# A change to a kernel

A Trainium2 kernel in raw Bass. Each change is traced through the code before it is run; then its result is given, and at the end why.

## The inputs

The reference program's inputs, by name, type and shape:

~~~text
x: float32 [128, 64, 128]
ctx_768: float32 [128, 64, 96]
g_xattn: float32 [2]
g_ffn: float32 [2]
L0_xattn_Wq: float32 [128, 512]
L0_xattn_Wk: float32 [96, 512]
L0_xattn_Wv: float32 [96, 512]
L0_xattn_Wo: float32 [512, 128]
L0_xattn_bo: float32 [128]
L0_ffn_gate_query: float32 [16, 128]
L0_ffn_log_temp: float32 []
L0_ffn_w1: float32 [16, 128, 512]
L0_ffn_b1: float32 [16, 512]
L0_ffn_w2: float32 [16, 512, 128]
L0_ffn_b2: float32 [16, 128]
L1_xattn_Wq: float32 [128, 1024]
L1_xattn_Wk: float32 [96, 1024]
L1_xattn_Wv: float32 [96, 1024]
L1_xattn_Wo: float32 [1024, 128]
L1_xattn_bo: float32 [128]
L1_ffn_Wr: float32 [128, 8]
L1_ffn_br: float32 [8]
L1_ffn_W1: float32 [8, 128, 128]
L1_ffn_b1: float32 [8, 128]
L1_ffn_W2: float32 [8, 128, 128]
L1_ffn_b2: float32 [8, 128]
~~~

## The kernel

This version passes the check below. Parts that the changes do not touch are left out, as marked.

~~~python
from contextlib import ExitStack
import concourse.bass as bass
from concourse import mybir
F32 = mybir.dt.float32
F16 = mybir.dt.float16
U32 = mybir.dt.uint32
I32 = mybir.dt.int32
ALU = mybir.AluOpType
ACT = mybir.ActivationFunctionType
AX = mybir.AxisListType
P = 128
B, N, D, DC = 128, 64, 128, 96
NT = B * N // P
DH = 64
NE, CAP, DFF = 16, 32, 512
FT = DFF // P
ITERS = 6
# ... lines 18 to 20 left out
    def __init__(self, reg, mult, off):
        self.reg, self.mult, self.off = reg, mult, off
# ... lines 23 to 26 left out
    def div(self, g):
        return Step(self.reg, self.mult // g, self.off // g)
    def mod(self, m):
        assert self.reg is None or self.mult % m == 0
        return self.off % m
    def inside(self, n):
        return True if self.reg is not None else 0 <= self.off < n
    def upto(self, n):
        return self if self.reg is not None or self.off <= n else Step(None, 0, n)
    def times(self, k, add=0):
        if self.reg is None:
            return self.off * k + add
        return self.reg * (self.mult * k) + (self.off * k + add)
# ... lines 40 to 43 left out
    def __init__(self, handle, start):
        self.handle, self.start = handle, start
def wait(eng, sem, step, per=1, add=0):
    if isinstance(sem, Counter):
        sem, add = sem.handle, add + sem.start
    if step.reg is None and step.times(per, per + add) <= 0:
        return
    eng.wait_ge(sem, step.times(per, per + add))
# ... lines 52 to 66 left out
def _build(nc, whole, I, out):
    made = {}
    def sb(ctx, name, shape, dt):
        made[name] = made.get(name, 0) + 1
        return ctx.enter_context(nc.sbuf_tensor(f"{name}_{made[name]}", shape, dt))
    def ps(ctx, name, shape, dt):
        made[name] = made.get(name, 0) + 1
        return ctx.enter_context(nc.psum_tensor(f"{name}_{made[name]}", shape, dt))
    def sem(name):
        return nc.alloc_semaphore(name=name)
    class Sems:
        def __init__(self, stage):
            self.stage, self.all = stage, {}
# ... lines 80 to 87 left out
        for to, frm in pairs:
# ... lines 89 to 91 left out
    ident16 = sb(whole, "ident16", [P, P], F16)
    ident32 = sb(whole, "ident32", [P, P], F32)
# ... lines 94 to 97 left out
    zero_col = sb(whole, "zero_col", [P, 1], F32)
    gates = sb(whole, "gates", [P, 4], F32)
    tanh_g = sb(whole, "tanh_g", [P, 4], F32)
    half_g = sb(whole, "half_g", [P, 1], F32)
    stats = sb(whole, "stats", [P, NT, 6], F32)
    mean = sb(whole, "mean", [P, NT], F32)
    rstd = sb(whole, "rstd", [P, NT], F32)
# ... lines 105 to 117 left out
        def _(e):
            n = load_all(e, S0["gates"], [(gates[:, 0:2], I["g_xattn"].partition_broadcast(P)),
                                        (gates[:, 2:4], I["g_ffn"].partition_broadcast(P))])
            e.wait_ge(S0["gates"], n)
            e.wait_ge(S0["zero"], 1)
            e.activation(tanh_g[:], gates[:], ACT.Tanh, bias=zero_col[:]).then_inc(S0["tanh"], 1)
            e.wait_ge(S0["tanh"], 1)
            e.activation(half_g[:], tanh_g[:, 3:4], ACT.Copy, scale=1.0 / TOPK)
        @block.vector
        def _(e):
            e.memset(zero_col[:], 0.0).then_inc(S0["zero"], 1)
            e.memset(eps_col[:], EPS)
            for q in range(4):
                e.memset(block_of_p[32 * q:32 * q + 32, :], float(N * (q % 2)))
            e.wait_ge(S0["iota"], 1)
            e.tensor_scalar(token_of_p[64:P, :], token_of_p[64:P, :], -float(N), None, ALU.add)
# ... lines 134 to 150 left out
            e_dve.tensor_tensor(lo, raw, hi, ALU.subtract).then_inc(s["w_lo"], 1)
# ... lines 152 to 154 left out
    def matmul3(e, to, left, right, start=True, stop=True, **flags):
        three = products((left, right))
        for n, (a, b) in enumerate(three):
            last = e.matmul(to, a, b, start=start and n == 0, stop=stop and n == 2, **flags)
        return last
    def queue_norm_vector(e, s, lnt):
# ... lines 161 to 172 left out
    def queue_norm_scalar(e, s, lnt):
        e.wait_ge(s["v"], 5)
        e.activation(lnt[:, 2, :], lnt[:, 1, :], ACT.Sqrt, bias=eps_col[:], scale=1.0 / D).then_inc(s["sqrt"], 1)
# ... lines 176 to 186 left out
    def norm_statistics(tag):
        s = Sems(tag)
        with ExitStack() as c:
            lnt = sb(c, "lnt", [P, 3, NT], F32)
            with nc.Block() as block:
                @block.vector
                def _(e):
                    queue_norm_vector(e, s, lnt)
                @block.scalar
                def _(e):
                    queue_norm_scalar(e, s, lnt)
        s.close()
    def fold_weights(s, G, raw, wqT, wkT, wvT, AT, Bw, psW, psA, psB):
# ... lines 200 to 232 left out
        def scalar(e):
            for g in range(G):
# ... lines 235 to 237 left out
                e.activation(wqT[:], psW[:, 0], ACT.Copy).then_inc(s["wT_scalar"], 1)
                e.activation(wkT[:], psW[:, 1, :, 0:DC], ACT.Copy).then_inc(s["wT_scalar"], 1)
                for n, (frm, to) in enumerate(parts(g, 0)):
                    e.wait_ge(s["fold"], 2 * g + n + 1)
                    e.activation(to, frm, ACT.Copy).then_inc(s["fold_hi"], 1)
        def vector(e):
            for g in range(G):
                e.wait_ge(s["wT"], g + 1)
                if g:
                    e.wait_ge(s["fold"], 2 * g)
                e.tensor_copy(wvT[:], psW[:, 2, :, 0:DC]).then_inc(s["wT_vector"], 1)
                for n, ((frm, to), (_, hi)) in enumerate(zip(parts(g, 1), parts(g, 0))):
# ... lines 250 to 256 stand in the diff
        with ExitStack() as c:
            AT = sb(c, "AT", [DC, 2, G, 8, D], F16)
            Bw = sb(c, "Bw", [DC, 2, G, 2, 4, D], F16)
            bo_rep = sb(c, "bo_rep", [P, D], F32)
# ... lines 261 to 266 stand in the diff
                wqT = sb(cw, "wqT", [P, 4, P], F32)
                wkT = sb(cw, "wkT", [P, 4, DC], F32)
                wvT = sb(cw, "wvT", [P, 4, DC], F32)
# ... lines 270 to 275 stand in the diff
                fold_tensor, fold_scalar, fold_vector = fold_weights(
                    s, G, (raw[:, 0, :], raw[0:DC, 1, :], raw[0:DC, 2, :], raw_o),
                    wqT, wkT, wvT, AT, Bw, psW, psA, psB)
                with nc.Block() as block:
                    @block.sync
                    def _(e):
                        load_all(e, s["w"], weights + [(bo_rep[:], bo.partition_broadcast(P))])
                        if first:
# ... lines 284 to 291 stand in the diff
                    @block.scalar
                    def _(e):
                        if not first:
                            queue_norm_scalar(e, s, lnt)
                        fold_scalar(e)
                        if first:
                            queue_norm_scalar(e, s, lnt)
                    @block.vector
                    def _(e):
# ... lines 301 to 308 left out
                        e.wait_ge(s["rstd"], 1)
                        e.scalar_tensor_tensor(nmr[:], mean[:], -1.0, rstd[:], ALU.mult, ALU.mult)
            cT = sb(c, "cT", [DC, 2, 2, P], F16)
            xn = sb(c, "xna", [P, 2, D], F32)
            xT = sb(c, "xTa", [P, 2, P], F32)
# ... lines 314 to 329 left out
            psX = psXC[:, 0:P]
# ... lines 331 to 333 left out
            class Unit:
                def __init__(self, j, k):
                    self.j = j - k
                    self.on = self.j.inside(U)
                    self.par = self.j.mod(2)
                    self.g = self.j.mod(2 * G) % G
                    self.t, self.tp = self.j.div(G), (self.j.mod(2 * G) // G) % 2
                    self.opens, self.closes = self.on and self.g == 0, self.on and self.g == G - 1
            def ring(t, tp):
                return (t - tp).div(2)
            with nc.Block() as block:
                @block.sync
# ... lines 346 to 351 stand in the diff
                            wait(e, s["ct"], a.t)
                            e.dma_start(context_T[bass.ds(a.t.value, 1)].rearrange("o p k -> p (o k)"),
                                        cT[:, a.tp].rearrange("p h t -> p (h t)")).then_inc(s[f"stored{a.tp}"], 16)
                        else:
                            wait(e, s["Vb"], a.j - G - 1)
# ... lines 357 to 363 stand in the diff
                @block.tensor
                def _(e):
                    def body(j):
# ... lines 367 to 375 left out
                        def keys(a, b):
# ... lines 377 to 381 left out
                            last.then_inc(s[f"U{b}"], 1)
                        if a.opens:
                            wait(e, s["ln"], a.t)
                            wait(e, s["ct" if first else "xt"], a.t - 1)
                            e.transpose(psX, xn[:, a.tp, :], ident32[:]).then_inc(s["X"], 1)
# ... lines 387 to 438 left out
                def _(e):
                    def body(j):
# ... lines 441 to 449 left out
                        if a.opens:
                            wait(e, s["X"], a.t - 2)
                            e.activation(xn[:, a.tp, :], tile_of(a.t, x), ACT.Identity, bias=column_of(a.t, nmr),
                                         scale=column_of(a.t, rstd)).then_inc(s["ln"], 1)
# ... lines 454 to 465 left out
                        if first and a.on:
# ... lines 467 to 469 left out
                            e.activation(cT[:, a.tp], psC, ACT.Copy).then_inc(s["ct"], 1)
# ... lines 471 to 476 left out
                        if a.on:
                            wait(e, s["S"], a.j - 2)
                            for b in range(2):
                                wait(e, s[f"U{b}"], a.j)
                                e.activation(u[:, a.par, 4 * b:4 * b + 4].rearrange("p h l -> p (h l)"),
                                             psU[:, b, :], ACT.Copy).then_inc(s[f"uc{b}"], 1)
                    pipeline(e, body, 0, U + 2, 4, U, 4)
                @block.gpsimd
                def _(e):
                    def body(j):
# ... lines 487 to 497 left out
                        if a.opens:
                            wait(e, s["ln"], a.t)
                            e.tensor_tensor(tile_of(a.t, x), tile_of(a.t, x), bo_rep[:], ALU.add).then_inc(s["bo"], 1)
                        if a1.on:
                            wait(e, s["rden"], a1.j)
# ... lines 503 to 508 stand in the diff
                    def body(j):
                        a, a1, a2, a3 = (Unit(j, k) for k in range(4))
                        def value_lo(a, b, name):
                            wait(e, s["vh" + name], a.j)
                            e.tensor_tensor(vB[:, a.par, 1, b].rearrange("p k d -> p (k d)"), psV[:, b, :],
                                            vB[:, a.par, 0, b].rearrange("p k d -> p (k d)"), ALU.subtract)\
                             .then_inc(s["vl" + name], 1)
                        if a1.on:
                            wait(e, s["exp"], a1.j)
                            wait(e, s["mul"], a1.j - 2)
                            e.tensor_reduce(den[:, a1.par, :], E[:, a1.par], AX.X, ALU.add).then_inc(s["den"], 1)
                            wait(e, s["den"], a1.j)
                            e.reciprocal(rden[:, a1.par, :], den[:, a1.par, :]).then_inc(s["rden"], 1)
# ... lines 522 to 526 left out
                        if a.on:
                            wait(e, s["S"], a.j)
                            e.tensor_reduce(top[:], psS[:], AX.X, ALU.max).then_inc(s["max"], 1)
                            wait(e, s["max"], a.j)
                            wait(e, s["plo"], a.j - 2)
                            e.tensor_tensor(E[:, a.par], psS[:], top[:].unsqueeze(2).broadcast_to([P, 8, N]),
                                            ALU.subtract).then_inc(s["sub"], 1)
# ... lines 534 to 536 left out
                        if a1.on:
                            value_lo(a1, 0, "a")
                        if a2.closes:
                            wait(e, s["PV"], a2.j)
                            wait(e, s["bo"], a2.t)
                            e.scalar_tensor_tensor(tile_of(a2.t, x), psY[:, 0:D], gate, tile_of(a2.t, x),
# ... lines 543 to 758 stand in the diff
                            chosen = k0 * ROUNDS + 4 * r
                            taken = k0 * (ROUNDS - 1) + 4 * r
                            left = [lg[:, k0 + k, :] if r == 0 else row[:, k, :] for k in range(4)]
# ... lines 762 to 781 left out
                def _(e):
                    for k in range(NE):
                        e.wait_ge(s["idx"], k // 4 + 1)
                        for q in range(4):
                            e.matmul(psG[32 * q:32 * q + 32, k, :], vals[:, k, :], ident32[:, q::4],
                                     start=True, stop=True)
                            last = e.matmul(psI[32 * q:32 * q + 32, k, :], idx32[:, k, :], ident32[:, q::4],
# ... lines 789 to 796 stand in the diff
        ROWS = GB * CAP
        RT = ROWS // P
        NG = B // GB
        with ExitStack() as c:
            ones = sb(c, "ones", [64, P], F16)
            xnf = sb(c, "xnfe", [P, 2, D], F32)
            xn = sb(c, "xne", [P, 2, 2, D], F16)
# ... lines 804 to 817 left out
                def _(e):
                    for n in seeded.values():
                        e.sem_inc(n.handle, n.start)
                @block.vector
                def _(e):
                    e.memset(ones[:], 1.0)
            def flat(G, per, i, mult, off):
                reg = 0 if isinstance(G, int) else G * per
                if isinstance(G, int):
                    off += G * per
                if i is not None:
                    reg = reg + i * mult
                return Step(None, 0, off) if isinstance(reg, int) else Step(reg, 1, off)
            class At:
                def __init__(self, G, e, i=None):
                    self.G, self.e, self.i = G, e, i
                    self.par = e % 2
                    self.fixed = isinstance(G, int)
                    self.j = flat(G, NE, i, 4, e)
                    self.k, self.bp = (e + 1) // 2, (e + 1) % 2
                    self.t = flat(G, GT, i, 2, GT + self.k)
# ... lines 839 to 872 left out
            with nc.Block() as block:
                @block.tensor
                def _(e):
# ... lines 876 to 893 left out
                    def body(a):
# ... lines 895 to 952 left out
                def _(e):
# ... lines 954 to 964 left out
                    def body(a):
# ... lines 966 to 980 left out
                        for ft in range(FT):
                            if ft == 2:
                                others()
                            if a.has(1):
# ... lines 985 to 987 left out
                                e.activation(g32[:, ft, :], psH[:, ft, :], ACT.Gelu_apprx_tanh,
                                             bias=b1T[:, bass.ds(a.expert(1) * FT + ft, 1)]).then_inc(s["gelu"], 1)
# ... lines 990 to 996 left out
                def _(e):
# ... lines 998 to 1063 left out
                    def residual(G):
                        wait(e, seeded["A"], At(G, NE - 1).j)
                        for q in range(2):
                            xs = x[:].rearrange("p (t h) d -> p t h d", h=2)[:, bass.ds(G * RT, RT), q, :]
                            last = e.scalar_tensor_tensor(xs, psA[:, q], gate, xs, ALU.mult, ALU.add)
# ... lines 1069 to 1074 left out
    def routed(tag, so):
        norm_statistics(tag + "n")
        s = Sems(tag)
        with ExitStack() as c:
# ... lines 1079 to 1122 left out
                    def _(e):
                        e.iota(i8[:], [[1, NE1]], base=0, channel_multiplier=0,
                               allow_small_or_imprecise_dtypes=True).then_inc(s["i8"], 1)
# ... lines 1126 to 1128 left out
                    def _(e):
                        e.wait_ge(s["var"], 1)
                        e.activation(sd[:, 0:1], mv[:, 1:2], ACT.Sqrt, bias=eps_col[:]).then_inc(s["sd"], 1)
                        e.wait_ge(s["c"], 64)
                        split(e, None, s, 0, *parts[0])
                        e.wait_ge(s["ln0"], 1)
                        split(e, None, s, 1, *parts[1])
                        e.wait_ge(s["w"], 32)
                        split(e, None, s, 2, *parts[2])
                        split(e, None, s, 3, *parts[3])
# ... lines 1139 to 1195 left out
            TS = 2
            BK = 2 * TS * TOPK
            STEPS = NT // TS
            xnf = sb(c, "xnfr", [P, 2, TS, D], F32)
            xn = sb(c, "xnr", [P, 2, 2, TS, D], F16)
            xT = sb(c, "xTr", [P, 2, 2, TS * P], F16)
# ... lines 1202 to 1205 left out
            psX = ps(c, "psXr", [P, 2, TS, P], F16)
# ... lines 1207 to 1210 left out
            with nc.Block() as block:
                @block.tensor
                def _(e):
# ... lines 1214 to 1218 left out
                    def body(j):
# ... lines 1220 to 1259 left out
                def _(e):
                    def body(j):
# ... lines 1262 to 1276 left out
                def _(e):
                    def body(j):
# ... lines 1279 to 1289 left out
                        if (j + 2).inside(STEPS):
                            par = (j + 2).mod(2)
                            wait(e, s["x_hi"], j + 2)
                            e.tensor_tensor(xn[:, par, 1], xnf[:, par], xn[:, par, 0], ALU.subtract)\
                             .then_inc(s["x_lo"], 1)
                        if (j + 1).inside(STEPS):
                            wait(e, s["X"], j + 1)
                            e.tensor_copy(xT[:, (j + 1).mod(2)], psX[:].rearrange("p h k t -> p h (k t)"))\
                             .then_inc(s["xT"], 1)
                        if j.inside(STEPS):
                            wait(e, s["H"], j)
                            wait(e, s["gelu"], j - 1)
                            bias = b1s[:, bass.ds(j.times(2 * TS), 2 * TS), :].rearrange("p b k -> p (b k)")
                            e.tensor_tensor(a32[:], psH[:, j.mod(2)], bias.unsqueeze(2).broadcast_to([P, BK, N]),
                                            ALU.add).then_inc(s["bias"], 1)
                        if (j - 3).inside(STEPS):
# ... lines 1306 to 1308 left out
                            e.scalar_tensor_tensor(xs, psZ[:, t.mod(2), 0:TS, :], half_g[:], xs,
                                                   ALU.mult, ALU.add).then_inc(s["res"], 1)
                        if (j + 3).inside(STEPS):
                            par = (j + 3).mod(2)
                            wait(e, s["x_lo"], j + 1)
# ... lines 1314 to 1317 left out
                            last.then_inc(s["ln"], 1)
                    pipeline(e, body, -3, STEPS + 3, 6, STEPS - 4, 2)
                @block.sync
                def _(e):
                    for k in range(0, NT, 8):
                        e.wait_ge(s["res"], (k + 8) // TS)
                        e.dma_start(ov[:, k:k + 8, :], x[:, k:k + 8, :]).then_inc(so, 16)
# ... lines 1325 to 1333 stand in the diff
_OUTS = [((B, N, D), "float32")]
def kernel(**inputs):
    import numpy as _np
# ... lines 1337 to 1347 left out
    shape, dtype = _OUTS[0]
# ... lines 1349 to 1352 left out
~~~

## The check

Each version is built for the chip and then run in the instruction-level simulator with its race detector on. The run must end, and the outputs must be finite and agree with the reference within bounds. A version can fail by a data race, a semaphore race, a deadlock, NaN or inf, wrong values, a read of memory that it has not written, or a refusal by the build. The simulator fills memory that was never written with NaN and refuses most reads of bytes that still belong to an earlier tile.

## Change 1, to the kernel above

~~~diff
--- before.py
+++ after.py
@@ -250,7 +250,8 @@
                     e.wait_ge(s["fold_hi"], 2 * g + n + 1)
                     e.tensor_tensor(to, frm, hi, ALU.subtract).then_inc(s["fold_lo"], 1)
         return tensor, scalar, vector
-    def attention(tag, G, Wq, Wk, Wv, Wo, bo, gate, first=False):
+    def attention(tag, G, Wq, Wk, Wv, Wo, bo, gate, ew=None):
+        first = ew is not None
         U = NT * G
         INNER = 512 * G
         s = Sems(tag)
@@ -261,6 +262,16 @@
             nmr = sb(c, "nmr", [P, NT], F32)
             if first:
                 ctx32 = sb(c, "ctx32", [P, NT, DC], F32)
+                rawe = sb(c, "rawe", [P, 2, DFF], F32)
+                w1v = I["L0_ffn_w1"].rearrange("e d f -> d e f")
+                w2v = I["L0_ffn_w2"].rearrange("e (k p) d -> p e k d", p=P)
+                def load_w1(e, n):
+                    e.dma_start(rawe[:, 0], w1v[:, bass.ds(n.value, 1), :].rearrange("d e f -> d (e f)"))\
+                     .then_inc(s["ew1"], 16)
+                def load_w2(e, n):
+                    e.dma_start(rawe[:, 1].rearrange("p (k d) -> p k d", d=D),
+                                w2v[:, bass.ds(n.value, 1)].rearrange("p e k d -> p (e k) d"))\
+                     .then_inc(s["ew2"], 16)
             with ExitStack() as cw:
                 lnt = sb(cw, "lnt", [P, 3, NT], F32)
                 raw = sb(cw, "raw", [P, 4, INNER], F32)
@@ -270,6 +281,9 @@
                 psW = ps(cw, "psW", [P, 3, 4, P], F32)
                 psA = ps(cw, "psA", [P, 2, 512], F32)
                 psB = ps(cw, "psB", [P, 2, 512], F32)
+                if first:
+                    raw_b2 = sb(cw, "raw_b2", [64, NE * D], F32)
+                    hi_b2 = sb(cw, "hi_b2", [64, NE * D], F16)
                 raw_o = raw[:, 3, :].rearrange("p (k d) -> p k d", d=D)
                 weights = [(raw[:, 0, :], Wq), (raw[0:DC, 1, :], Wk), (raw[0:DC, 2, :], Wv),
                            (raw_o, Wo.rearrange("(k p) d -> p k d", p=P))]
@@ -284,8 +298,33 @@
                             load_x(e, s)
                             for t in range(0, NT, 16):
                                 e.dma_start(ctx32[:, t:t + 16, :], cv[:, t:t + 16, :]).then_inc(s[f"c{t}"], 16)
+                            with nc.allow_non_contiguous_dma("a small bias, transposed once"):
+                                e.dma_start(ew.b1T[:], I["L0_ffn_b1"].rearrange("e (k p) -> p (e k)", p=P))\
+                                 .then_inc(s["b1"], 16)
+                            e.dma_start(ew.gq[:], I["L0_ffn_gate_query"]).then_inc(s["gq"], 16)
+                            e.dma_start(ew.temp[:, 0:1], I["L0_ffn_log_temp"].partition_broadcast(P))\
+                             .then_inc(s["temp"], 16)
+                            e.wait_ge(s["b2_zero"], 2)
+                            for r in (0, 32):
+                                e.dma_start(raw_b2[r:r + 1, :], I["L0_ffn_b2"].rearrange("e d -> (e d)").unsqueeze(0))\
+                                 .then_inc(s["b2"], 16)
                             for t in range(0, NT, 16):
                                 e.wait_ge(s[f"c{t}"], 16)
+                            for name in ("b1", "gq", "temp"):
+                                e.wait_ge(s[name], 16)
+                    @block.gpsimd
+                    def _(e):
+                        if first:
+                            b2_flat = ew.b2[:].rearrange("p e d -> p (e d)")
+                            e.memset(raw_b2[:], 0.0).then_inc(s["b2_zero"], 1)
+                            e.memset(b2_flat, 0.0).then_inc(s["b2_zero"], 1)
+                            e.wait_ge(s["b2_zero"], 2)
+                            e.wait_ge(s["b2"], 32)
+                            e.tensor_copy(hi_b2[:], raw_b2[:]).then_inc(s["b2_hi"], 1)
+                            e.wait_ge(s["b2_hi"], 1)
+                            e.tensor_copy(b2_flat[0:1], hi_b2[0:1]).then_inc(s["b2_pair"], 1)
+                            e.wait_ge(s["b2_pair"], 1)
+                            e.tensor_tensor(b2_flat[32:33], raw_b2[32:33], hi_b2[32:33], ALU.subtract)
                     @block.tensor
                     def _(e):
                         fold_tensor(e)
@@ -346,6 +385,16 @@
                 def _(e):
                     def body(j):
                         a = Unit(j, 0)
+                        if first and a.par == 0:
+                            turn = a.j.mod(4)
+                            if turn == 0:
+                                n = a.j.div(4)
+                                wait(e, s["ew_lo"], n, 2, -1)
+                                load_w2(e, n)
+                            elif (a.j + 2).inside(U):
+                                n = (a.j - 2).div(4) + 1
+                                wait(e, s["ew_lo"], n, 2, -2)
+                                load_w1(e, n)
                         if not a.opens:
                             return
                         if first:
@@ -357,7 +406,9 @@
                             e.dma_start(cT[:, a.tp].rearrange("p h t -> p (h t)"),
                                         context_T[bass.ds(a.t.value, 1)].rearrange("o p k -> p (o k)"))\
                              .then_inc(s[f"ctx{a.tp}"], 16)
-                    pipeline(e, body, 0, U, 4, U, 4)
+                    if first:
+                        load_w1(e, Step(None, 0, 0))
+                    pipeline(e, body, 0, U, 4, U - 4, 4)
                     if first:
                         for tp in range(2):
                             e.wait_ge(s[f"stored{tp}"], 16 * NT // 2)
@@ -503,6 +554,17 @@
                             e.tensor_tensor(E[:, a1.par], E[:, a1.par],
                                             rden[:, a1.par, :].unsqueeze(2).broadcast_to([P, 8, N]), ALU.mult)\
                              .then_inc(s["mul"], 1)
+                        if first and a.on:
+                            turn = a.j.mod(4)
+                            n = (a.j - turn).div(4)
+                            w = ew.w1 if turn < 2 else ew.w2.rearrange("p h e k d -> p h e (k d)")
+                            hi, lo = (w[:, hl, bass.ds(n.value, 1), :].rearrange("p e f -> p (e f)") for hl in range(2))
+                            if turn % 2 == 0:
+                                wait(e, s["ew1" if turn == 0 else "ew2"], n, 16)
+                                e.tensor_copy(hi, rawe[:, turn // 2]).then_inc(s["ew_hi"], 1)
+                            else:
+                                wait(e, s["ew_hi"], n, 2, turn // 2 - 1)
+                                e.tensor_tensor(lo, rawe[:, turn // 2], hi, ALU.subtract).then_inc(s["ew_lo"], 1)
                     pipeline(e, body, 0, U + 2, 4, U, 4)
                 @block.vector
                 def _(e):
@@ -543,216 +605,217 @@
                                                    ALU.mult, ALU.add).then_inc(s["res"], 1)
                     pipeline(e, body, 0, U + 3, 4, U, 4)
         s.close()
-    def expert_choice(tag, gate):
-        norm_statistics(tag + "n")
+    class ExpertWeights:
+        def __init__(self, c):
+            self.w1 = sb(c, "ew1", [P, 2, NE, DFF], F16)
+            self.w2 = sb(c, "ew2", [P, 2, NE, FT, D], F16)
+            self.b1T = sb(c, "eb1T", [P, NE * FT], F32)
+            self.b2 = sb(c, "eb2", [64, NE, D], F16)
+            self.gq = sb(c, "gq32", [NE, D], F32)
+            self.temp = sb(c, "temp", [P, 3], F32)
+    def expert_choice(tag, gate, ew):
         with ExitStack() as c:
-            w1 = sb(c, "ew1", [P, 2, NE, DFF], F16)
-            w2 = sb(c, "ew2", [P, 2, NE, FT, D], F16)
             idx16 = sb(c, "idx16", [P, NE * CAP], F16)
             gate_slot = sb(c, "gate_slot", [P, NE, 32], F32)
             tok_slot = sb(c, "tok_slot", [P, NE, 32], F32)
-            b1T = sb(c, "eb1T", [P, NE * FT], F32)
-            b2 = sb(c, "eb2", [64, NE, D], F16)
-            select_tokens(tag + "s", w1, w2, idx16, gate_slot, tok_slot, b1T, b2)
-            run_experts(tag + "e", gate, w1, w2, idx16, gate_slot, tok_slot, b1T, b2)
-    def select_tokens(tag, w1, w2, idx16, gate_slot, tok_slot, b1T, b2):
+            select_tokens(tag + "s", ew, idx16, gate_slot, tok_slot)
+            run_experts(tag + "e", gate, ew, idx16, gate_slot, tok_slot)
+    def select_tokens(tag, ew, idx16, gate_slot, tok_slot):
         s = Sems(tag)
+        temp = ew.temp
         with ExitStack() as c:
             lg = sb(c, "lg", [P, NE, N], F32)
+            rs = sb(c, "rs", [P, N], F32)
+            lg_dram = nc.dram_tensor("gate_logits", [B, NE, N], F32).ap()
+            rs_dram = nc.dram_tensor("token_scale", [NT, P], F32).ap()
             with ExitStack() as cl:
-                gq32 = sb(cl, "gq32", [P, NE], F32)
-                gq = sb(cl, "gq", [P, 2, NE], F16)
                 LT = 4
                 STEPS = NT // LT
-                xnf = sb(cl, "xnf", [P, 2, LT, D], F32)
-                xn = sb(cl, "xn", [P, 2, 2, LT, D], F16)
-                xT = sb(cl, "xTs", [P, 2, 2, LT * P], F16)
-                L = sb(cl, "L", [NE, NT * P], F32)
+                lnt = sb(cl, "lnt", [P, 3, NT], F32)
+                rsT = sb(cl, "rsT", [NT, P], F32)
+                gsum = sb(cl, "gsum", [NE, 2], F32)
+                gqc = sb(cl, "gqc", [NE, D], F32)
+                gq = sb(cl, "gq", [P, 2, 32], F16)
+                xh = sb(cl, "xh", [P, 2, 2, LT, D], F16)
+                xT = sb(cl, "xTs", [P, 2, 2, LT, P], F16)
+                L = sb(cl, "L", [P, 2, P], F32)
                 psX = ps(cl, "psXs", [P, 2, 2, LT, P], F16)
-                psL = ps(cl, "psL", [NE, 2, LT * P], F32)
+                psL = ps(cl, "psL", [P, 2, 512], F32)
+                psG = ps(cl, "psG", [P, 512], F32)
                 with nc.Block() as block:
                     @block.sync
                     def _(e):
-                        with nc.allow_non_contiguous_dma("a small weight, transposed once"):
-                            e.dma_start(gq32[:], I["L0_ffn_gate_query"].rearrange("e d -> d e")).then_inc(s["gq"], 16)
-                        wait(e, s["l"], Step(None, 0, STEPS - 1))
-                        for k in range(NE):
-                            e.dma_start(lg[:, k, :], L[k:k + 1].rearrange("e (b n) -> e b n", n=N))\
-                             .then_inc(s["lg"], 16)
-                        e.wait_ge(s["lg"], 16 * NE)
+                        e.wait_ge(s["rsT"], 1)
+                        e.dma_start(rs_dram, rsT[:]).then_inc(s["rs_out"], 16)
+                        e.wait_ge(s["rs_out"], 16)
+                        e.dma_start(rs[:], rs_dram.rearrange("t (b n) -> (t b) n", n=N)).then_inc(s["rs"], 16)
+                        for j in range(STEPS):
+                            e.wait_ge(s["l"], j + 1)
+                            for k in range(LT):
+                                t = LT * j + k
+                                e.dma_start(lg_dram[2 * t:2 * t + 2].rearrange("b e n -> e b n"),
+                                            L[32 * k:32 * k + NE, j % 2, :].rearrange("e (b n) -> e b n", n=N))\
+                                 .then_inc(s[f"lg_out{j % 2}"], 16)
+                        for par in range(2):
+                            e.wait_ge(s[f"lg_out{par}"], 16 * LT * STEPS // 2)
+                        e.dma_start(lg[:], lg_dram).then_inc(s["lg"], 16)
+                        e.wait_ge(s["lg"], 16)
+                        e.wait_ge(s["rs"], 16)
                     @block.tensor
                     def _(e):
-                        def body(j):
-                            if (j + 1).inside(STEPS):
-                                par = (j + 1).mod(2)
-                                wait(e, s["x_lo"], j + 1)
-                                wait(e, s["xT"], j - 1)
-                                for hl in range(2):
-                                    for k in range(LT):
-                                        last = e.transpose(psX[:, par, hl, k, :], xn[:, par, hl, k, :], ident16[:])
-                                last.then_inc(s["X"], 1)
-                            if j.inside(STEPS):
-                                par = j.mod(2)
-                                if j.reg is None:
-                                    wait(e, s["gq_lo"], Step(None, 0, 0))
-                                wait(e, s["xT"], j)
-                                wait(e, s["l"], j - 2)
-                                matmul3(e, psL[:, par], (gq[:, 0, :], gq[:, 1, :]),
-                                        (xT[:, par, 0, :], xT[:, par, 1, :])).then_inc(s["L"], 1)
-                        pipeline(e, body, -1, STEPS, 2, STEPS - 2, 2)
+                        def logits(j):
+                            par = j % 2
+                            e.wait_ge(s["xT"], j + 1)
+                            if j >= 2:
+                                e.wait_ge(s["l"], j - 1)
+                            for n, (gl, xl) in enumerate(((0, 0), (0, 1), (1, 0))):
+                                for k in range(LT):
+                                    last = e.matmul(psL[32 * k:32 * k + 32, par, 0:P], gq[:, gl, :], xT[:, par, xl, k, :],
+                                                    start=n == 0, stop=n == 2)
+                            last.then_inc(s["L"], 1)
+                        e.wait_ge(s["gqc"], 1)
+                        e.transpose(psG[:, 0:NE], gqc[:], ident32[0:NE, 0:NE]).then_inc(s["gqT"], 1)
+                        for j in range(STEPS):
+                            par = j % 2
+                            e.wait_ge(s["x_lo"], j + 1)
+                            if j >= 2:
+                                e.wait_ge(s["xT"], j - 1)
+                            for hl in range(2):
+                                for k in range(LT):
+                                    last = e.transpose(psX[:, par, hl, k, :], xh[:, par, hl, k, :], ident16[:])
+                            last.then_inc(s["X"], 1)
+                            if j == 0:
+                                e.wait_ge(s["gq_lo"], 1)
+                            if j == 2:
+                                e.wait_ge(s["rstd"], 1)
+                                e.wait_ge(s["gq_lo"], 1)
+                                e.transpose(psG[0:NT, P:2 * P], rstd[:], ident32[:]).then_inc(s["rT"], 1)
+                            if j >= 1:
+                                logits(j - 1)
+                        logits(STEPS - 1)
                     @block.scalar
                     def _(e):
-                        e.wait_ge(s["gq"], 16)
-                        e.activation(gq[:, 0, :], gq32[:], ACT.Copy).then_inc(s["gq_hi"], 1)
-                        def body(j):
-                            if (j + 2).inside(STEPS):
-                                par = (j + 2).mod(2)
-                                wait(e, s["ln"], j + 2)
-                                wait(e, s["X"], j)
-                                e.activation(xn[:, par, 0], xnf[:, par], ACT.Copy).then_inc(s["x_hi"], 1)
-                            if j.inside(STEPS):
-                                wait(e, s["L"], j)
-                                e.activation(L[:, bass.ds(j.times(LT * P), LT * P)], psL[:, j.mod(2)], ACT.Copy)\
-                                 .then_inc(s["l"], 1)
-                        pipeline(e, body, -2, STEPS, 2, STEPS - 2, 2)
+                        def hi(j):
+                            if j >= 2:
+                                e.wait_ge(s["X"], j - 1)
+                            e.activation(xh[:, j % 2, 0], x[:, LT * j:LT * j + LT, :], ACT.Copy).then_inc(s["x_hi"], 1)
+                        def out(j):
+                            e.wait_ge(s["L"], j + 1)
+                            if j >= 2:
+                                e.wait_ge(s[f"lg_out{j % 2}"], 16 * LT * (j // 2))
+                            e.activation(L[:, j % 2], psL[:, j % 2, 0:P], ACT.Copy).then_inc(s["l"], 1)
+                        hi(0)
+                        queue_norm_scalar(e, s, lnt)
+                        e.wait_ge(s["gqT"], 1)
+                        e.activation(gq[:, 0, 0:NE], psG[:, 0:NE], ACT.Copy).then_inc(s["gq_hi"], 1)
+                        hi(1)
+                        e.activation(temp[:, 1:2], temp[:, 0:1], ACT.Exp, bias=zero_col[:], scale=-1.0).then_inc(s["rt"], 1)
+                        for j in range(STEPS):
+                            if j + 2 < STEPS:
+                                hi(j + 2)
+                            if j == 2:
+                                e.wait_ge(s["rT"], 1)
+                                e.activation(rsT[:], psG[0:NT, P:2 * P], ACT.Copy).then_inc(s["rsT"], 1)
+                            out(j)
                     @block.gpsimd
                     def _(e):
-                        def body(j):
-                            par = j.mod(2)
-                            wait(e, s["x_hi"], j)
-                            e.tensor_tensor(xn[:, par, 1], xnf[:, par], xn[:, par, 0], ALU.subtract)\
+                        for j in range(STEPS):
+                            e.wait_ge(s["x_hi"], j + 1)
+                            e.tensor_tensor(xh[:, j % 2, 1], x[:, LT * j:LT * j + LT, :], xh[:, j % 2, 0], ALU.subtract)\
                              .then_inc(s["x_lo"], 1)
-                        pipeline(e, body, 0, STEPS, 2, STEPS - 2, 2)
                     @block.vector
                     def _(e):
+                        e.memset(gq[:], 0.0).then_inc(s["gq_zero"], 1)
+                        e.wait_ge(s["gq_zero"], 1)
+                        e.tensor_reduce(gsum[:, 0:1], ew.gq[:], AX.X, ALU.add).then_inc(s["gsum"], 1)
+                        e.wait_ge(s["gsum"], 1)
+                        e.tensor_scalar(gsum[:, 1:2], gsum[:, 0:1], -1.0 / D, None, ALU.mult).then_inc(s["gmean"], 1)
+                        e.wait_ge(s["gmean"], 1)
+                        e.tensor_scalar(gqc[:], ew.gq[:], gsum[:, 1:2], None, ALU.add).then_inc(s["gqc"], 1)
+                        queue_norm_vector(e, s, lnt)
                         e.wait_ge(s["gq_hi"], 1)
-                        e.tensor_tensor(gq[:, 1, :], gq32[:], gq[:, 0, :], ALU.subtract).then_inc(s["gq_lo"], 1)
-                        def body(j):
-                            if (j + 3).inside(STEPS):
-                                par = (j + 3).mod(2)
-                                wait(e, s["x_lo"], j + 1)
-                                for k in range(LT):
-                                    t = (j + 3).times(LT, k)
-                                    last = e.tensor_scalar(xnf[:, par, k], x[:, bass.ds(t, 1), :]
-                                                           .rearrange("p o d -> p (o d)"),
-                                                           mean[:, bass.ds(t, 1)], rstd[:, bass.ds(t, 1)],
-                                                           ALU.subtract, ALU.mult)
-                                last.then_inc(s["ln"], 1)
-                            if (j + 1).inside(STEPS):
-                                par = (j + 1).mod(2)
-                                wait(e, s["X"], j + 1)
-                                wait(e, s["L"], j - 1)
-                                e.tensor_copy(xT[:, par], psX[:, par].rearrange("p h k t -> p h (k t)"))\
-                                 .then_inc(s["xT"], 1)
-                        pipeline(e, body, -3, STEPS, 2, STEPS - 4, 2)
+                        e.tensor_tensor(gq[:, 1, 0:NE], psG[:, 0:NE], gq[:, 0, 0:NE], ALU.subtract).then_inc(s["gq_lo"], 1)
+                        for j in range(STEPS):
+                            e.wait_ge(s["X"], j + 1)
+                            if j >= 2:
+                                e.wait_ge(s["L"], j - 1)
+                            e.tensor_copy(xT[:, j % 2], psX[:, j % 2]).then_inc(s["xT"], 1)
+                        e.wait_ge(s["rs"], 16)
+                        e.wait_ge(s["rt"], 1)
+                        e.tensor_scalar(rs[:], rs[:], temp[:, 1:2], None, ALU.mult).then_inc(s["rs_t"], 1)
+                        e.wait_ge(s["lg"], 16)
+                        e.wait_ge(s["rs_t"], 1)
+                        e.tensor_tensor(lg[:], lg[:], rs[:].unsqueeze(1).broadcast_to([P, NE, N]), ALU.mult)
             z = sb(c, "z", [P, NE, N], F32)
             m = sb(c, "m", [P, N], F32)
             total = sb(c, "total", [P, N], F32)
-            temp = sb(c, "temp", [P, 3], F32)
             ROUNDS = CAP // 8
             row = sb(c, "row", [P, 4, N], F32)
             i32 = sb(c, "i32", [P, NE, CAP], U32)
             vals = sb(c, "vals", [P, NE, CAP], F32)
             idx32 = sb(c, "idx32", [P, NE, CAP], F32)
-            raw = sb(c, "rawe", [P, 2, 4, DFF], F32)
-            raw_b2 = sb(c, "raw_b2", [64, NE * D], F32)
-            hi_b2 = sb(c, "hi_b2", [64, NE * D], F16)
             psG = ps(c, "psG", [P, NE, 32], F32)
             psI = ps(c, "psI", [P, NE, 32], F32)
-            w1v = I["L0_ffn_w1"].rearrange("e d f -> d e f")
-            w2v = I["L0_ffn_w2"].rearrange("e (k p) d -> p e k d", p=P)
             with nc.Block() as block:
-                @block.sync
-                def _(e):
-                    e.dma_start(temp[:, 0:1], I["L0_ffn_log_temp"].partition_broadcast(P)).then_inc(s["temp"], 16)
-                    with nc.allow_non_contiguous_dma("a small bias, transposed once"):
-                        e.dma_start(b1T[:], I["L0_ffn_b1"].rearrange("e (k p) -> p (e k)", p=P)).then_inc(s["b1"], 16)
-                    e.wait_ge(s["b2_zero"], 2)
-                    for r in (0, 32):
-                        e.dma_start(raw_b2[r:r + 1, :], I["L0_ffn_b2"].rearrange("e d -> (e d)").unsqueeze(0))\
-                         .then_inc(s["b2"], 16)
-                    for k in range(8):
-                        if k >= 2:
-                            e.wait_ge(s["w_lo"], k - 1)
-                        g = 4 * (k % 4)
-                        if k < 4:
-                            e.dma_start(raw[:, k % 2], w1v[:, g:g + 4, :]).then_inc(s[f"raw{k % 2}"], 16)
-                        else:
-                            e.dma_start(raw[:, k % 2].rearrange("p e (k d) -> p e k d", d=D),
-                                        w2v[:, g:g + 4]).then_inc(s[f"raw{k % 2}"], 16)
-                    e.wait_ge(s["b1"], 16)
-                @block.gpsimd
-                def _(e):
-                    b2_flat = b2[:].rearrange("p e d -> p (e d)")
-                    e.memset(raw_b2[:], 0.0).then_inc(s["b2_zero"], 1)
-                    e.memset(b2_flat, 0.0).then_inc(s["b2_zero"], 1)
-                    e.wait_ge(s["b2_zero"], 2)
-                    e.wait_ge(s["b2"], 32)
-                    e.tensor_copy(hi_b2[:], raw_b2[:]).then_inc(s["b2_hi"], 1)
-                    e.wait_ge(s["b2_hi"], 1)
-                    e.tensor_copy(b2_flat[0:1], hi_b2[0:1]).then_inc(s["b2_pair"], 1)
-                    e.wait_ge(s["b2_pair"], 1)
-                    e.tensor_tensor(b2_flat[32:33], raw_b2[32:33], hi_b2[32:33], ALU.subtract)\
-                     .then_inc(s["b2_pair"], 1)
-                    e.wait_ge(s["b2_pair"], 2)
-                    for k in range(8):
-                        g = 4 * (k % 4)
-                        to = [w1[:, hl, g:g + 4, :] if k < 4 else
-                              w2[:, hl, g:g + 4].rearrange("p e k d -> p e (k d)") for hl in range(2)]
-                        e.wait_ge(s[f"raw{k % 2}"], 16 * (k // 2 + 1))
-                        e.tensor_copy(to[0], raw[:, k % 2]).then_inc(s["w_hi"], 1)
-                        e.wait_ge(s["w_hi"], k + 1)
-                        e.tensor_tensor(to[1], raw[:, k % 2], to[0], ALU.subtract).then_inc(s["w_lo"], 1)
                 views = []
                 for n, order in ((N, "p e n -> p n e"), (NE, "p e n -> p e n")):
                     halves = []
                     for hf in range(2):
                         q = slice(hf * n // 2, hf * n // 2 + n // 2)
-                        tv, zv = (v[:].rearrange(order)[:, q, :] for v in (lg, z))
-                        halves.append((tv, zv, m[:, q],
-                                       m[:, q].unsqueeze(2).broadcast_to([P, n // 2, NE * N // n]), total[:, q]))
+                        shape = [P, n // 2, NE * N // n]
+                        halves.append(tuple(v[:].rearrange(order)[:, q, :] for v in (lg, z))
+                                      + (m[:, q], m[:, q].unsqueeze(2).broadcast_to(shape),
+                                         total[:, q], total[:, q].unsqueeze(2).broadcast_to(shape)))
                     views.append(halves)
                 @block.scalar
                 def _(e):
-                    e.wait_ge(s["temp"], 16)
-                    e.activation(temp[:, 1:2], temp[:, 0:1], ACT.Exp, bias=zero_col[:]).then_inc(s["et"], 1)
-                    with e.Fori(0, ITERS) as i:
-                        j = Step(i, 1, 0)
+                    for axis, halves in enumerate(views):
+                        for hf, (tv, zv, mx, mb, tot, tb) in enumerate(halves):
+                            e.wait_ge(s[f"z{axis}"], hf + 1)
+                            e.activation(zv, zv, ACT.Exp, bias=zero_col[:]).then_inc(s[f"e{axis}"], 1)
+                        if axis == 0:
+                            for hf, (tv, zv, mx, mb, tot, tb) in enumerate(halves):
+                                e.wait_ge(s["s0"], hf + 1)
+                                e.activation(tot, tot, ACT.Ln, bias=zero_col[:]).then_inc(s["l0"], 1)
+                @block.vector
+                def _(e):
+                    for axis, halves in enumerate(views):
+                        for tv, zv, mx, mb, tot, tb in halves:
+                            e.tensor_reduce(mx, tv, AX.X, ALU.max).then_inc(s[f"m{axis}"], 1)
+                        for hf, (tv, zv, mx, mb, tot, tb) in enumerate(halves):
+                            e.wait_ge(s[f"m{axis}"], hf + 1)
+                            e.tensor_tensor(zv, tv, mb, ALU.subtract).then_inc(s[f"z{axis}"], 1)
+                        for hf, (tv, zv, mx, mb, tot, tb) in enumerate(halves):
+                            e.wait_ge(s[f"e{axis}"], hf + 1)
+                            e.tensor_reduce(tot, zv, AX.X, ALU.add).then_inc(s[f"s{axis}"], 1)
+                        if axis == 0:
+                            for hf, (tv, zv, mx, mb, tot, tb) in enumerate(halves):
+                                e.wait_ge(s["l0"], hf + 1)
+                                e.tensor_tensor(mx, mx, tot, ALU.add).then_inc(s["u0"], 1)
+                            for hf, (tv, zv, mx, mb, tot, tb) in enumerate(halves):
+                                e.wait_ge(s["u0"], hf + 1)
+                                e.tensor_tensor(tv, tv, mb, ALU.subtract).then_inc(s["t0"], 1)
+                            e.wait_ge(s["t0"], 2)
+                        else:
+                            for hf, (tv, zv, mx, mb, tot, tb) in enumerate(halves):
+                                e.wait_ge(s["s1"], hf + 1)
+                                e.reciprocal(tot, tot).then_inc(s["r1"], 1)
+                            for hf, (tv, zv, mx, mb, tot, tb) in enumerate(halves):
+                                e.wait_ge(s["r1"], hf + 1)
+                                e.tensor_tensor(tv, zv, tb, ALU.mult).then_inc(s["p"], 1)
+                            e.wait_ge(s["p"], 2)
+                    for k in range(ITERS - 1):
                         for axis, halves in enumerate(views):
-                            for hf, (tv, zv, mx, mb, tot) in enumerate(halves):
-                                wait(e, s[f"z{axis}"], j, 2, hf - 1)
-                                e.activation(zv, zv, ACT.Exp, bias=zero_col[:]).then_inc(s[f"e{axis}"], 1)
-                            for hf, (tv, zv, mx, mb, tot) in enumerate(halves):
-                                wait(e, s[f"s{axis}"], j, 2, hf - 1)
-                                e.activation(tot, tot, ACT.Ln, bias=zero_col[:]).then_inc(s[f"l{axis}"], 1)
-                    e.wait_ge(s["t1"], 2 * ITERS)
-                    e.activation(lg[:], lg[:], ACT.Exp, bias=zero_col[:]).then_inc(s["aff"], 1)
-                @block.vector
-                def _(e):
-                    e.wait_ge(s["et"], 1)
-                    e.reciprocal(temp[:, 2:3], temp[:, 1:2]).then_inc(s["rt"], 1)
-                    e.wait_ge(s["rt"], 1)
-                    e.tensor_scalar(lg[:], lg[:], temp[:, 2:3], None, ALU.mult).then_inc(s["t"], 1)
-                    e.wait_ge(s["t"], 1)
-                    with e.Fori(0, ITERS) as i:
-                        j = Step(i, 1, 0)
-                        for axis, halves in enumerate(views):
-                            for tv, zv, mx, mb, tot in halves:
-                                e.tensor_reduce(mx, tv, AX.X, ALU.max).then_inc(s[f"m{axis}"], 1)
-                            for hf, (tv, zv, mx, mb, tot) in enumerate(halves):
-                                wait(e, s[f"m{axis}"], j, 2, hf - 1)
-                                e.tensor_tensor(zv, tv, mb, ALU.subtract).then_inc(s[f"z{axis}"], 1)
-                            for hf, (tv, zv, mx, mb, tot) in enumerate(halves):
-                                wait(e, s[f"e{axis}"], j, 2, hf - 1)
-                                e.tensor_reduce(tot, zv, AX.X, ALU.add).then_inc(s[f"s{axis}"], 1)
-                            for hf, (tv, zv, mx, mb, tot) in enumerate(halves):
-                                wait(e, s[f"l{axis}"], j, 2, hf - 1)
-                                e.tensor_tensor(mx, mx, tot, ALU.add).then_inc(s[f"u{axis}"], 1)
-                            for hf, (tv, zv, mx, mb, tot) in enumerate(halves):
-                                wait(e, s[f"u{axis}"], j, 2, hf - 1)
-                                e.tensor_tensor(tv, tv, mb, ALU.subtract).then_inc(s[f"t{axis}"], 1)
-                            wait(e, s[f"t{axis}"], j, 2)
-                    e.wait_ge(s["aff"], 1)
+                            done = 4 * k + 2 * axis
+                            for tv, zv, mx, mb, tot, tb in halves:
+                                e.tensor_reduce(tot, tv, AX.X, ALU.add).then_inc(s["ps"], 1)
+                            for hf, (tv, zv, mx, mb, tot, tb) in enumerate(halves):
+                                e.wait_ge(s["ps"], done + hf + 1)
+                                e.reciprocal(tot, tot).then_inc(s["pr"], 1)
+                            for hf, (tv, zv, mx, mb, tot, tb) in enumerate(halves):
+                                e.wait_ge(s["pr"], done + hf + 1)
+                                e.tensor_tensor(tv, tv, tb, ALU.mult).then_inc(s["p"], 1)
+                            e.wait_ge(s["p"], done + 4)
                     for k0 in range(0, NE, 4):
                         for r in range(ROUNDS):
                             eight = slice(8 * r, 8 * r + 8)
@@ -789,8 +852,9 @@
                                             start=True, stop=True)
                     last.then_inc(s["slots"], 1)
         s.close()
-    def run_experts(tag, gate, w1, w2, idx16, gate_slot, tok_slot, b1T, b2):
+    def run_experts(tag, gate, ew, idx16, gate_slot, tok_slot):
         s = Sems(tag)
+        w1, w2, b1T, b2 = ew.w1, ew.w2, ew.b1T, ew.b2
         seeded = {n: Counter(s[n], 16) for n in ("xadd", "A")}
         GB = 16
         GT = GB * N // P
@@ -1325,9 +1389,11 @@
                     e.wait_ge(so, 16 * NT // 8)
         s.close()
     S0.close()
-    attention("a0", 1, I["L0_xattn_Wq"], I["L0_xattn_Wk"], I["L0_xattn_Wv"], I["L0_xattn_Wo"],
-              I["L0_xattn_bo"], tanh_g[:, 0:1], first=True)
-    expert_choice("m", tanh_g[:, 2:3])
+    with ExitStack() as c:
+        ew = ExpertWeights(c)
+        attention("a0", 1, I["L0_xattn_Wq"], I["L0_xattn_Wk"], I["L0_xattn_Wv"], I["L0_xattn_Wo"],
+                  I["L0_xattn_bo"], tanh_g[:, 0:1], ew)
+        expert_choice("m", tanh_g[:, 2:3], ew)
     attention("a1", 2, I["L1_xattn_Wq"], I["L1_xattn_Wk"], I["L1_xattn_Wv"], I["L1_xattn_Wo"],
               I["L1_xattn_bo"], tanh_g[:, 1:2])
     routed("r", sem("out"))
~~~

### Trace

1. Hunks in order.
 - `attention` takes `ew`, with `first = ew is not None`.
 - New `rawe` [P,2,512] F32, loaders `load_w1`/`load_w2`, semaphores `ew1`, `ew2`.
 - `raw_b2`, `hi_b2` in the fold scope. Fold-block sync loads `b1T`, `gq`, `temp`, `b2`; a new gpsimd section splits b2.
 - Sync pipeline: weight loads on even units, loop end now `U - 4`.
 - Gpsimd pipeline: hi/lo split of one expert per four units (`ew_hi`, `ew_lo`).
 - `ExpertWeights`; `norm_statistics` dropped from `expert_choice`.
 - `select_tokens`: logits from raw x with centred `gq`, DRAM bounces `lg_dram`, `rs_dram`, PSUM `psX`, `psL`, `psG`; Sinkhorn made linear after its first iteration.
 - `run_experts` unpacks `ew`; call site wrapped in an ExitStack.

2. Space. ew1 32768 + ew2 32768 + b1T 256 + b2 4096 + gq 512 + temp 12 is about 70.4 KB per partition. During the fold it sits with x 32768, ctx32 24576, rawe 4096, raw 8192, raw_b2 8192, hi_b2 4096, AT and Bw 8192, wT tiles 6144: about 167 KB against roughly 208 KiB usable. The unit-phase buffers are partly left out; raw, raw_b2, hi_b2 and the wT tiles are gone by then. Logit PSUM: psX is 2·2·4·128·2 = 4096 B (2 banks), psL 2 banks, psG 1, so 5 of 8.

3. Fold block. Both memsets raise `b2_zero` to 2; sync waits 2 before its row DMAs; gpsimd waits `b2` 32, so both rows landed. `hi_b2`, `b2_flat[0:1]`, then `b2_flat[32:33]` are separated by `b2_hi` and `b2_pair` waits. b1, gq and temp each have a semaphore waited to 16 before the block ends. The last subtract has no increment, but its reader is stages later, past the end of this block.

4. Loop bounds. U = 64 with G = 1. Sync now runs 0..3 unrolled, 4..59 looped (14 trips of 4), 60..63 unrolled. This matters because `inside` returns True for a register step: at j=62 `(a.j + 2).inside(U)` must be False, and j=62 is static, so no 17th w1 load. j=58 gives n = 56/4+1 = 15. For a1, U=128: 4..123 is 30 trips. `mod(4)` needs a multiplier divisible by 4, which the unroll of 4 gives.

5. `wait` yields `n*per + per + add`. Load_w2(n) waits `ew_lo` ≥ 2n+1; load_w1(n) waits 2n. Gpsimd raises `ew_lo` to 2n+1 after w1's lo (turn 1) and 2n+2 after w2's lo (turn 3). rawe[:,1] needs 2n and rawe[:,0] needs 2n−1, so both waits are sufficient, one stricter than needed. First trips: j=0 waits 1, j=2 (n=1) waits 2, j=4 waits 3; last j=60 waits 31.

6. Does that extra strictness deadlock? Sync j=0 waits for gpsimd unit 1, before storing cT(0). Gpsimd 0 needs `ew1` 16, issued before the pipeline. Gpsimd 1 needs ln(1) and rden(0), hence exp(0). Scalar's cT(2) presumably needs the store of tile 0, but cT(0) and cT(1) do not. In general sync j (even) needs gpsimd j+1, which needs rden(j); the store held back is first missed by cT(j+2). The exp lines of scalar are left out; exp(j) needs S(j), which needs u(j) at the end of scalar body j, and vector takes it as `a1` in body j+1, so body j+1 is its natural place, before cT(j+2). cT(j+1) needs store j−1, already issued. Sync 2 needs gpsimd 3, which needs `ew2` 16 from sync 0. No cycle appears.

7. Gpsimd split. Turn 1 waits `ew_hi` 2n+1, turn 3 waits 2n+2, matching one increment each at turns 0 and 2. `ew1`/`ew2` wait 16(n+1), with the next load issued only after the prior one was consumed, so no mixed increments. At j=64, 65 `a.on` is False. `ew.w2.rearrange(...)` is called without `[:]`; the other on-chip tensors printed are indexed first. Nothing printed says that it is refused.

8. Logit math. gqc = gq − mean(gq); x·gqc = (x − mean)·gq. Multiplying by rstd and exp(−log_temp) restores the old logits over temperature. rsT is [64,128] with t on rows; viewed "(t b) n" it gives row 2t+b, the batch order of `lg_dram[2 * t:2 * t + 2]`. Three hi/lo products remain.

9. Logit synchronisation. Vector zeroes gq, then gqc; PE transposes into psG[:,0:16]; scalar takes hi, vector takes lo after `gq_hi`; PE reuses the psG bank at j=2 only after `gq_lo`. Is a reader of psG still live? Only scalar's rsT read, after `rT`. xh: hi(j) waits X ≥ j−1, so transposes of j−2 are done. psX rewrite waits xT ≥ j−1; xT rewrite waits L ≥ j−1; psL rewrite waits l ≥ j−1. Each parity is its own bank.

10. psL holds four open groups per bank, `psL[32 * k:32 * k + 32, par, 0:P]`, all started at n=0. The Trainium skill's PSUM page says that a start clears bank × written quadrants, so groups in different quadrants are independent; M=32 fills a quadrant exactly. gq columns 16..31 are memset, so no unwritten weights.

11. Cycle at j=2. Scalar out(2) waits `lg_out0` 64; sync first waits `rsT`, which scalar emits before out(2) once `rT` arrives. PE j=2 needs x_lo 3; hi(2) needs X 1. rstd needs sqrt, queued after hi(0) and before gq_hi. Out(0) needs L 1 from PE j=1; out(1) needs L 2 from PE j=2. It moves. Out(14) waits 448; the final is 16·4·8 = 512. Each parity's next DMAs follow `l`, itself after the wait, so counts are exact.

12. DRAM and tail. rs is read after `rs_out`, lg after all `lg_out`. Vector waits rs, rt, lg and rs_t before scaling. mean and rstd are still written through `queue_norm_vector`, for run_experts. The printed norm helpers use only vector and scalar; part is left out, but `norm_statistics` called them with fresh semaphores.

13. Sinkhorn. Iteration one, axis 0 is in logs; axis 1 ends as z/total, p = 2. Then 5 linear iterations: p waits are done+4 = 4, 6, ..., 22; total 2+20 = 22. ps and pr wait 1..20. Could a sum be zero, giving inf? After axis 0 each token has some expert ≥ 1/16, and axis 1's total is at most 64 times a max of at most 1, so that entry stays about ≥ 1/1024. Six iterations match, and the final values are already probabilities, so dropping the last Exp is right. Each in-place write follows a wait on its operand.

14. Weighing. The riskiest new access is sync refilling rawe while gpsimd splits it; `wait(e, s["ew_lo"], n, 2, -1)` and the −2 form close it, and step 6 finds no cycle. Residual doubt lies in the unindexed rearrange and the left-out scalar order. The forecast is a pass.

Verdict before the run: it passes the check (chance of passing: 80 in 100).

### Result

The version passed the check.

## Why change 1 passed

A near version read memory that it had not written, or went out of bounds:

~~~text
RuntimeError: Attempt to read data for psum tensor psL_1 (id: 11) accessed memory that's potentially conflicting with
  - psV_1 (line 74, 
~~~

From that version to this one:

~~~diff
--- before.py
+++ after.py
@@ -636,5 +636,5 @@
                 gsum = sb(cl, "gsum", [NE, 2], F32)
                 gqc = sb(cl, "gqc", [NE, D], F32)
-                gq = sb(cl, "gq", [P, 2, NE], F16)
+                gq = sb(cl, "gq", [P, 2, 32], F16)
                 xh = sb(cl, "xh", [P, 2, 2, LT, D], F16)
                 xT = sb(cl, "xTs", [P, 2, 2, LT, P], F16)
@@ -671,5 +671,5 @@
                             for n, (gl, xl) in enumerate(((0, 0), (0, 1), (1, 0))):
                                 for k in range(LT):
-                                    last = e.matmul(psL[32 * k:32 * k + NE, par, 0:P], gq[:, gl, :], xT[:, par, xl, k, :],
+                                    last = e.matmul(psL[32 * k:32 * k + 32, par, 0:P], gq[:, gl, :], xT[:, par, xl, k, :],
                                                     start=n == 0, stop=n == 2)
                             last.then_inc(s["L"], 1)
@@ -708,5 +708,5 @@
                         queue_norm_scalar(e, s, lnt)
                         e.wait_ge(s["gqT"], 1)
-                        e.activation(gq[:, 0, :], psG[:, 0:NE], ACT.Copy).then_inc(s["gq_hi"], 1)
+                        e.activation(gq[:, 0, 0:NE], psG[:, 0:NE], ACT.Copy).then_inc(s["gq_hi"], 1)
                         hi(1)
                         e.activation(temp[:, 1:2], temp[:, 0:1], ACT.Exp, bias=zero_col[:], scale=-1.0).then_inc(s["rt"], 1)
@@ -726,4 +726,6 @@
                     @block.vector
                     def _(e):
+                        e.memset(gq[:], 0.0).then_inc(s["gq_zero"], 1)
+                        e.wait_ge(s["gq_zero"], 1)
                         e.tensor_reduce(gsum[:, 0:1], ew.gq[:], AX.X, ALU.add).then_inc(s["gsum"], 1)
                         e.wait_ge(s["gsum"], 1)
@@ -733,5 +735,5 @@
                         queue_norm_vector(e, s, lnt)
                         e.wait_ge(s["gq_hi"], 1)
-                        e.tensor_tensor(gq[:, 1, :], psG[:, 0:NE], gq[:, 0, :], ALU.subtract).then_inc(s["gq_lo"], 1)
+                        e.tensor_tensor(gq[:, 1, 0:NE], psG[:, 0:NE], gq[:, 0, 0:NE], ALU.subtract).then_inc(s["gq_lo"], 1)
                         for j in range(STEPS):
                             e.wait_ge(s["X"], j + 1)
~~~

The place where the near version broke was the evacuation of `psL`. Scalar copies all 128 partitions: `e.activation(L[:, j % 2], psL[:, j % 2, 0:P], ACT.Copy)`.

In this version every partition it reads has been written. Four groups of three matmuls write `psL[32 * k:32 * k + 32, par, 0:P]` for k = 0 to 3. The stationary operand is `gq = sb(cl, "gq", [P, 2, 32], F16)`, and `e.memset(gq[:], 0.0)` fills its columns 16 to 31. The copy waits on `L`.

The near version wrote `psL[32 * k:32 * k + NE, par, 0:P]`, 16 rows in each 32. That left 4 × 16 = 64 of the 128 partitions unwritten under the same full copy. The message names `psL_1` as read where memory may conflict with `psV_1`, the attention stage's PSUM tensor. The repair leaves the copy as it was and makes the matmuls fill the gap rows, so those rows are the bytes refused. The deciding rule is the check's own: most reads of bytes that still belong to an earlier tile are refused, and a scalar copy's read of `psL` is among them.

Sync takes only `L[32 * k:32 * k + NE, j % 2, :]`, so the gap rows never reach `lg_dram`. On a chip the near version would likely have copied stale values that nothing uses (not run). The four groups share a bank safely by the PSUM page's rule that groups in different quadrants are independent.

The trace in hindsight. One figure in step 2 is false: `wqT`, `wkT` and `wvT` take 2048 + 1536 + 1536 = 5120 bytes per partition, not 6144, so its listed sum is about 166 KB; its conclusion stands. Step 10 came nearest to the deciding point, with "M=32 fills a quadrant exactly" and the memset of columns 16 to 31. It used these for accumulation groups and unwritten weights, and never set them against scalar's 128-partition read of `psL`, which is the risk that the near run exposes. The last step called the `rawe` refill the riskiest access instead.

The pass settles the doubt about `ew.w2.rearrange` without `[:]`, and shows no deadlock in the simulator. Step 4's loop ranges rested on the left-out `pipeline`, step 6 on scalar's left-out exp lines, and step 12 partly on the left-out norm helpers.

To carry over. When matmul outputs are packed at 32-partition offsets and copied out of PSUM in one full-height read, check that the matmuls write every partition of that read, padding rows included, and that the padded weight columns are initialised.
